# A change to a kernel

A Trainium2 kernel in raw Bass. Each change is traced through the code before it is run; then its result is given, and at the end why.

## The inputs

From the reference program:

~~~python
kernel_name = 'mk_prb_d4_jaxref_r8_b79cc8'
~~~

The reference program's inputs, by name, type and shape:

~~~text
L0_attn_x: float32 [16, 256, 128]
L0_attn_Wq: float32 [128, 128]
L0_attn_bq: float32 [128]
L0_attn_Wk: float32 [128, 128]
L0_attn_bk: float32 [128]
L0_attn_Wv: float32 [128, 128]
L0_attn_bv: float32 [128]
L0_attn_Wp: float32 [128, 128]
L0_attn_bp: float32 [128]
L0_ffn_kernel: bfloat16 [128, 128]
L0_ffn_input_scale: float32 [1]
L0_ffn_kernel_scale: float32 [1]
L0_ffn_bias: bfloat16 [128]
L1_attn_Wq: float32 [128, 128]
L1_attn_Wk: float32 [128, 128]
L1_attn_Wv: float32 [128, 128]
L1_attn_Wo: float32 [128, 128]
L1_attn_norm_w: float32 [16]
L1_ffn_U1: float32 [128, 32]
L1_ffn_V1: float32 [32, 512]
L1_ffn_b1: float32 [512]
L1_ffn_U2: float32 [512, 32]
L1_ffn_V2: float32 [32, 128]
L1_ffn_b2: float32 [128]
L2_attn_Wq: float32 [512, 128]
L2_attn_Wk: float32 [512, 128]
L2_attn_Wv: float32 [1024, 128]
L2_ffn_Wq: float32 [128, 128]
L2_ffn_routers: float32 [255, 128]
L2_ffn_leaf_keys: float32 [256, 128]
L2_ffn_leaf_values: float32 [256, 128]
L2_ffn_Wout_w: float32 [128, 128]
L2_ffn_Wout_b: float32 [128]
L3_attn_ln_g: float32 [128]
L3_attn_ln_b: float32 [128]
L3_attn_in_proj_w: float32 [512, 128]
L3_attn_conv_w: float32 [256, 4]
L3_attn_conv_b: float32 [256]
L3_attn_x_proj_w: float32 [40, 256]
L3_attn_dt_proj_w: float32 [256, 8]
L3_attn_dt_proj_b: float32 [256]
L3_attn_A_log: float32 [256, 16]
L3_attn_D: float32 [256]
L3_attn_out_proj_w: float32 [128, 256]
L3_attn_res_scale: float32 []
L3_ffn_Wqkv: float32 [6, 128, 3072]
L3_ffn_q_scale: float32 [6, 64]
L3_ffn_k_scale: float32 [6, 64]
L3_ffn_Wo: float32 [6, 1024, 128]
L3_ffn_ln_g: float32 [6, 128]
L3_ffn_ln_b: float32 [6, 128]
L3_ffn_W1: float32 [6, 128, 682]
L3_ffn_b1: float32 [6, 682]
L3_ffn_W2: float32 [6, 341, 128]
L3_ffn_b2: float32 [6, 128]
~~~

## The kernel

This version passes the check below. Parts that the changes do not touch are left out, as marked.

~~~python
import numpy as np
import concourse.bass as bass
from concourse import mybir
from contextlib import ExitStack
F32 = mybir.dt.float32
BF16 = mybir.dt.bfloat16
I32 = mybir.dt.int32
ALU = mybir.AluOpType
ACT = mybir.ActivationFunctionType
AX = mybir.AxisListType
P = 128
NSEQ, SEQ = 16, 256
# ... lines 13 to 21 left out
        self.sem, self.per = sem, per
    def at(self, i, k=0):
        return self.sem, self.per * i + k + 1
# ... lines 25 to 32 left out
class Kernel:
# ... lines 34 to 37 left out
    def sb(self, name, shape, dt=F32):
        return self.part.buffers.enter_context(self.nc.sbuf_tensor(f"{self.part.tag}_{name}", shape, dt))
    def signals(self, *names):
        made = []
        for name in names:
            name, _, per = name.partition(":")
            made.append(Signal(self.part.sems.enter_context(self.nc.semaphore(f"{self.part.tag}_{name}")), int(per or 1)))
        self.part.raised += made
        return made
# ... lines 47 to 79 left out
        self.Z = self.sb("z", [P, NSEQ, SEQ + 1])
        self.ident = self.sb("ident", [P, P])
        self.identb = self.sb("identb", [P, P], BF16)
        self.PS = self.part.sems.enter_context(nc.psum_tensor("ps", [P, 8, 512], F32))
# ... lines 84 to 102 left out
    def L0(self):
        nc, d, PS, ident = self.nc, self.d, self.PS, self.ident
        H, HD = 16, 8
        RG, NM = 4, 4
        RW = P // RG
        UN, QB = 6, 3
# ... lines 109 to 134 left out
        xnT = self.sb("xnT", [P, 2, SEQ])
# ... lines 136 to 148 left out
        qk_mm, v_mm, q_in, k_in, v_in = self.signals("qk_mm", "v_mm", "q_in", "k_in", "v_in")
# ... lines 150 to 152 left out
        o_in, l_mm, l_ln, l_inv, o_norm, p_mm, x_done = self.signals("o_in", "l_mm", "l_ln", "l_inv", "o_norm", "p_mm", "x_done")
# ... lines 154 to 173 left out
        NW = 0
# ... lines 175 to 180 left out
        for to, fr in ((hmask[:, :], d["c_head16"]), (spare[:, :], d["c_spare"]), (cmask[:, :], d["c_causal"]), (keep01[:, :], d["c_causal01"]),
# ... lines 182 to 184 left out
            nc.scalar.dma_start(to, fr).then_inc(got_w.sem, 16)
            NW += 1
        for to, fr in ((fbias[:, :], row(d["L0_ffn_bias"], P)), (lsel[:, :], d["c_lsel"]), (wp[:, :, :], d["L0_attn_Wp_T"])):
            nc.sync.dma_start(to, fr).then_inc(got_w.sem, 16)
# ... lines 189 to 221 left out
        def seq(s):
            return 0 <= s < NSEQ
# ... lines 224 to 229 left out
        def pe(k):
            p = nc.tensor
            def tx(s):
# ... lines 233 to 235 left out
                if s:
                    p.wait_ge(*q_in.at(s - 1))
                    p.wait_ge(*k_in.at(s - 1))
# ... lines 239 to 247 left out
            def vp(s):
# ... lines 249 to 255 left out
                mm.then_inc(v_mm.sem)
# ... lines 257 to 276 left out
            def turn(s, j, n):
# ... lines 278 to 286 left out
            def both(s, j):
                a, t = seq(s + 1), seq(s)
                if a:
                    p.wait_ge(*q_in.at(s + 1))
                    p.wait_ge(*k_in.at(s + 1))
# ... lines 292 to 323 left out
            def turn_max(s):
# ... lines 325 to 327 left out
                p.wait_ge(*v_in.at(s))
                p.transpose(PS[:, 6, SEQ:SEQ + P], mxe[:, 0, :], ident[:, :])
                p.transpose(PS[:, 6, SEQ + P:2 * SEQ], mxe[:, 1, :], ident[:, :]).then_inc(m_turned.sem)
            def values(s, k):
# ... lines 332 to 336 left out
                p.wait_ge(*v_in.at(s))
# ... lines 338 to 350 left out
            def sl(s):
# ... lines 352 to 354 left out
                if s:
                    p.wait_ge(*x_done.at(s - 1))
                p.matmul(PS[:, 7, :], lsel[:, :], ob[:, :], start=True, stop=True).then_inc(l_mm.sem)
            def project(s):
                if not seq(s):
                    return
                p.wait_ge(*o_norm.at(s))
                p.wait_ge(*l_inv.at(s))
                for t in range(TILES):
                    for a in range(2):
                        mm = p.matmul(PS[:, 7, t * P:(t + 1) * P], rl[:, a * SEQ + t * P:a * SEQ + t * P + P], wp[:, a, :], start=(a == 0), stop=(a == 1))
                mm.then_inc(p_mm.sem)
            if k == NSEQ:
                values(k - 1, 2)
                p.wait_ge(*q_in.at(NSEQ - 1))
                p.wait_ge(*k_in.at(NSEQ - 1))
# ... lines 371 to 395 left out
        def act(k):
# ... lines 397 to 411 left out
            def xt(s):
# ... lines 413 to 415 left out
                if s >= 2:
                    a.wait_ge(*v_mm.at(s - 2))
                    a.wait_ge(*qk_mm.at(s - 2))
                    a.wait_ge(*xb_in.at(s - 2))
                a.activation(xnT[:, s % 2, :], PS[:, 5, 0:SEQ], ACT.Copy).then_inc(xnT_in.sem)
            def cast(s):
# ... lines 422 to 426 left out
                a.activation(xb[:, :], xnT[:, s % 2, :], ACT.Copy).then_inc(xb_in.sem)
            def scaled(s):
# ... lines 429 to 433 left out
                a.activation(yb[:, :, :].rearrange("p t d -> p (t d)"), PS[:, 6, 0:SEQ], ACT.Copy, scale=ssc[:, :]).then_inc(y_scaled.sem)
            def masked(s, n):
                if not seq(s):
                    return
                to, done = ((qm, q_in), (km, k_in))[n]
# ... lines 439 to 451 left out
            def out(s):
# ... lines 453 to 458 left out
                a.activation(ob[:, :], PS[:, 4, :], ACT.Copy).then_inc(o_in.sem)
# ... lines 460 to 496 left out
        def dve(k):
# ... lines 498 to 522 left out
            def value(s):
                if not seq(s):
                    return
                v.wait_ge(*v_mm.at(s))
# ... lines 527 to 532 left out
                op.then_inc(v_in.sem)
            def top(s, j):
# ... lines 535 to 540 left out
                to = mxe[:, t, :].rearrange("p (i v d) -> p i v d", v=NM, d=HD)[:, 2 * g:2 * g + 2, :, 0]
# ... lines 542 to 560 left out
            def residual(s):
# ... lines 562 to 565 left out
                v.tensor_tensor(self.tiles(s), self.tiles(s), PS[:, 7, 0:SEQ].rearrange("p (t d) -> p t d", t=TILES), ALU.add).then_inc(x_done.sem)
# ... lines 567 to 640 left out
        self.part.x_done = x_done
# ... lines 642 to 651 left out
        for engine in (nc.tensor, nc.scalar, nc.gpsimd):
# ... lines 653 to 659 left out
    def L1(self):
        nc, d, PS, ident = self.nc, self.d, self.PS, self.ident
        H, HD = 8, 16
        RG, NM = 4, 2
# ... lines 664 to 688 left out
        NW = 0
# ... lines 690 to 692 left out
        for to, fr in [(hmask[:, :], d["c_head8"]), (keep[:, :], d["c_causal01"]), (b1[:, :], d["L1_ffn_b1_T"]),
# ... lines 694 to 698 left out
            nc.sync.dma_start(to, fr).then_inc(got_w.sem, 16)
# ... lines 700 to 716 left out
        qk_mm, v_mm, q_in, k_in, k0_in, v_in, st_mm, state_in = self.signals("qk_mm", "v_mm", "q_in", "k_in", "k0_in", "v_in", "st_mm", "state_in")
        scored, s_kept, o_mm, o_sq, m2_in, ms_mm, ms_ln, ms_rs, oT_in = self.signals(
            "scored", "s_kept:2", "o_mm", "o_sq", "m2_in", "ms_mm", "ms_ln", "ms_rs", "oT_in")
        r_mm, r_in, h_mm, h_gelu, r2_mm, r2_in, p_mm, x_done = self.signals("r_mm", "r_in", "h_mm", "h_gelu", "r2_mm", "r2_in", "p_mm", "x_done")
        def rows(i):
            return slice(RW * i, RW * i + RW)
        def seq(s):
            return 0 <= s < NSEQ
        def pe(k):
            p = nc.tensor
            def tx(s):
# ... lines 728 to 730 left out
                if s:
                    p.wait_ge(*q_in.at(s - 1))
                    p.wait_ge(*k_in.at(s - 1))
                p.transpose(PS[:, 5, 0:P], xn[:, 0, :], ident[:, :])
                p.transpose(PS[:, 5, P:SEQ], xn[:, 1, :], ident[:, :]).then_inc(xn_turned.sem)
            def qk(s):
# ... lines 737 to 739 left out
                for n in range(2):
                    mm = p.matmul(PS[:, 5, n * SEQ:(n + 1) * SEQ], wt[:, n, :], xnT[:, :], start=True, stop=True)
                mm.then_inc(qk_mm.sem)
            def vk(s):
# ... lines 744 to 746 left out
                if s:
                    p.wait_ge(*r_in.at(s - 1))
                for t in range(TILES):
                    p.matmul(PS[:, 6, t * P:(t + 1) * P], xnT[:, t * P:(t + 1) * P], wt[:, 2, :], start=True, stop=True)
                p.matmul(PS[:, 6, SEQ:SEQ + P], xnT[:, 0:P], wt[:, 1, :], start=True, stop=True).then_inc(v_mm.sem)
            def state(s):
# ... lines 753 to 755 left out
                p.wait_ge(*v_in.at(s))
                p.matmul(PS[:, 6, 0:2 * P], k0[:, s % 2, :], v0[:, s % 2, :], start=True, stop=True).then_inc(st_mm.sem)
            def low(s):
# ... lines 759 to 762 left out
                p.matmul(PS[:, 6, 0:SEQ], u1[:, :, :].rearrange("p c r -> p (c r)"), xnT[:, :], start=True, stop=True).then_inc(r_mm.sem)
            def scores(s):
# ... lines 765 to 767 left out
                p.wait_ge(*q_in.at(s))
                p.wait_ge(*k_in.at(s))
# ... lines 770 to 777 left out
            def hidden(s):
                if not seq(s):
                    return
                p.wait_ge(*r_in.at(s))
# ... lines 782 to 785 left out
            def low2(s):
# ... lines 787 to 789 left out
                if s:
                    p.wait_ge(*x_done.at(s - 1))
# ... lines 792 to 794 left out
            def values(s):
# ... lines 796 to 800 left out
                p.wait_ge(*v_in.at(s))
                p.wait_ge(*q_in.at(s))
# ... lines 803 to 805 left out
                p.matmul(PS[:, 4, P:SEQ], sbd[:, 0, :], qT[:, b, P:SEQ], start=True, stop=False, skip_group_check=True)
                p.matmul(PS[:, 4, SEQ + P:2 * SEQ], sbd[:, 1, :], qT[:, b, P:SEQ], start=False, stop=False, skip_group_check=True)
                for t in range(TILES):
                    for u in range(NM):
                        for i in range(RG):
                            p.matmul(PS[rows(i), 4, t * P:(t + 1) * P], vz[:, b, t, i, u * RW:(u + 1) * RW], sT[:, i, u, t * P:(t + 1) * P],
                                     start=False, stop=True, skip_group_check=True)
                        for i in range(RG):
                            mm = p.matmul(PS[rows(i), 4, SEQ + t * P:SEQ + (t + 1) * P], onz[:, u, :], sT[:, i, u, t * P:(t + 1) * P],
                                          start=False, stop=True, skip_group_check=True)
# ... lines 816 to 824 left out
            def project(s):
                if not seq(s):
                    return
                p.wait_ge(*oT_in.at(s))
                p.wait_ge(*r2_in.at(s))
                p.wait_ge(*ms_ln.at(s))
                for t in range(TILES):
                    o = PS[:, 7, t * P:(t + 1) * P]
                    p.matmul(o, oT[:, t * P:(t + 1) * P], wt[:, 3, :], start=True, stop=False)
                    mm = p.matmul(o, qr[:, t * P:(t + 1) * P], v2[:, :], start=False, stop=True)
                mm.then_inc(p_mm.sem)
            if k == NSEQ:
                p.wait_ge(*r_in.at(NSEQ - 1))
# ... lines 838 to 840 left out
                project(k - 1)
# ... lines 842 to 844 left out
            project(k - 1)
# ... lines 846 to 853 left out
        def act(k):
# ... lines 855 to 869 left out
            def xt(s):
# ... lines 871 to 873 left out
                if s:
                    a.wait_ge(*v_mm.at(s - 1))
                    a.wait_ge(*qk_mm.at(s - 1))
                    a.wait_ge(*r_mm.at(s - 1))
                a.activation(xnT[:, :], PS[:, 5, 0:SEQ], ACT.Copy).then_inc(xnT_in.sem)
            def queries(s):
# ... lines 880 to 885 left out
                a.activation(qT[:, s % 2, :], PS[:, 5, 0:SEQ], ACT.Copy).then_inc(q_in.sem)
            def keys(s):
# ... lines 888 to 892 left out
                for u in range(NM):
                    op = a.activation(km[:, s % 2, u, :], PS[:, 5, SEQ:2 * SEQ], ACT.Copy, scale=mask[:, u:u + 1])
                op.then_inc(k_in.sem)
            def first_tile(s):
                if not seq(s):
                    return
                a.wait_ge(*v_mm.at(s))
                if s >= 2:
                    a.wait_ge(*st_mm.at(s - 2))
                a.activation(v0[:, s % 2, 0:P], PS[:, 6, 0:P], ACT.Copy)
                a.activation(k0[:, s % 2, :], PS[:, 6, SEQ:SEQ + P], ACT.Copy).then_inc(k0_in.sem)
            def low_in(s):
                if not seq(s):
                    return
                a.wait_ge(*r_mm.at(s))
                if s:
                    a.wait_ge(*h_mm.at(s - 1))
                a.activation(pr[:, :], PS[:, 6, 0:SEQ], ACT.Copy).then_inc(r_in.sem)
# ... lines 911 to 955 left out
        def dve(k):
# ... lines 957 to 971 left out
            def value(s):
                if not seq(s):
                    return
                v.wait_ge(*v_mm.at(s))
# ... lines 976 to 981 left out
                op.then_inc(v_in.sem)
# ... lines 983 to 1013 left out
            def residual(s):
# ... lines 1015 to 1018 left out
                v.tensor_tensor(self.tiles(s), self.tiles(s), PS[:, 7, 0:SEQ].rearrange("p (t d) -> p t d", t=TILES), ALU.add).then_inc(x_done.sem)
# ... lines 1020 to 1065 left out
        before = self.parts[0].x_done
# ... lines 1067 to 1072 left out
        xnT = self.Z[:, 0, 1:]
        qT = self.Z[:, 1:3, 1:]
        km = self.Z[:, 3:7, 1:].rearrange("p (b u) n -> p b u n", u=NM)
        sT = self.Z[:, 7:15, 1:].rearrange("p (i u) n -> p i u n", u=NM)
        k0 = self.Z[:, 15, 1:].rearrange("p (b n) -> p b n", b=2)
        nc.tensor.wait_ge(*w_ready.all(0))
        nc.scalar.wait_ge(*w_ready.all(0))
        self.part.turn = {"pe": pe, "act": act, "dve": dve, "pool": pool}
# ... lines 1081 to 1087 left out
        self.part.x_done = x_done
# ... lines 1089 to 1094 left out
    def L2(self):
        nc, d, PS, ident = self.nc, self.d, self.PS, self.ident
        H, R = 8, 64
        G, UN = 4, 4
        PAIRS = H // 2
        LEAVES, DEPTH = 256, 8
        GATES = LEAVES - 1
        wq = self.sb("wq", [P, H * R])
        wk = self.sb("wk", [P, H * R])
        wv = self.sb("wv", [P, H * P])
        fq = self.sb("fq", [P, P])
        rt = self.sb("rt", [P, GATES])
        lv = self.sb("lv", [P, 2, P])
        wo = self.sb("wo", [P, P])
        bo = self.sb("bo", [P, P])
        xn = self.sb("xn", [P, TILES, P])
# ... lines 1111 to 1130 stand in the diff
            return RN * (s if x[0] == "S" else s - 1) + RING.index(x)
        def pair(n):
            return PS[:, 2 * (n % 2):2 * (n % 2) + 2, :]
        def wait_pair(p, n):
            n -= 2
            while n >= -RN:
                x = RING[n % RN]
                s = n // RN + (x[0] != "S")
                if 0 <= s < NSEQ:
                    p.wait_ge(*(s_sub.at(s, int(x[1])) if x[0] == "S" else q_in.at(s) if x == "Q" else k_in.at(s) if x == "K" else v_in.at(s, int(x[1]))))
                    return
                n -= 2
        def seq(s):
            return 0 <= s < NSEQ
        def head(u, x):
# ... lines 1146 to 1170 stand in the diff
                    return
                p.wait_ge(*level.at(s, DEPTH - 1))
                p.wait_ge(*g_exp.at(s))
                for c in range(2):
# ... lines 1175 to 1187 stand in the diff
                n = slot(s, "Q")
                p.wait_ge(*xnT_in.at(s))
                wait_pair(p, n)
                for c in range(PAIRS):
                    mm = p.matmul(pair(n)[:, c // 2, c % 2 * SEQ:(c % 2 + 1) * SEQ], wq[:, c * P:(c + 1) * P], xnT[:, s % 2, :], start=True, stop=True)
                mm.then_inc(q_mm.sem)
            def keys(s):
# ... lines 1195 to 1199 left out
                for c in range(PAIRS):
                    mm = p.matmul(pair(n)[:, c // 2, c % 2 * SEQ:(c % 2 + 1) * SEQ], wk[:, c * P:(c + 1) * P], xnT[:, s % 2, :], start=True, stop=True)
                mm.then_inc(k_mm.sem)
            def values(s, t):
# ... lines 1204 to 1208 left out
                for c in range(2):
                    mm = p.matmul(pair(n)[:, c, :], xnT[:, s % 2, t * P:t * P + P], wv[:, c * 512:(c + 1) * 512], start=True, stop=True)
                mm.then_inc(v_mm.sem)
            def scores(s, u):
# ... lines 1213 to 1215 left out
                p.wait_ge(*q_in.at(s))
                p.wait_ge(*k_in.at(s))
# ... lines 1218 to 1223 left out
            def turn_p(s, u):
# ... lines 1225 to 1231 left out
                for c in range(2 * G):
                    mm = p.transpose(PS[:, 4 + c // 4, (c % 4) * P:(c % 4 + 1) * P], sm[:, u, c // 2, (c % 2) * P:(c % 2) * P + P], ident[:, :])
                mm.then_inc(p_turned.sem)
            def weighted(s, u):
                if not seq(s):
                    return
                p.wait_ge(*pT_in.at(s, u))
                if u == 0:
                    p.wait_ge(*v_in.all(s))
                    if s:
                        p.wait_ge(*x_done.at(s - 1))
# ... lines 1243 to 1256 stand in the diff
                p.wait_ge(*s_sub.all(NSEQ - 1))
                p.wait_ge(*v_in.all(NSEQ - 1))
# ... lines 1259 to 1266 stand in the diff
            weighted(k - 1, 2)
# ... lines 1268 to 1284 stand in the diff
            turn_p(k, 3)
        def act(k):
            a = nc.scalar
            def ln(s):
                if not seq(s):
                    return
# ... lines 1291 to 1298 left out
                if s:
                    a.wait_ge(*xn_out.all(s - 1))
                a.activation(rs[:, :, 0], ls[:, :, 0], ACT.Exp, scale=-0.5).then_inc(rstd.sem)
            def xt(s):
                if not seq(s):
                    return
# ... lines 1305 to 1319 stand in the diff
                a.wait_ge(*g_mm.at(s))
                if s:
                    a.wait_ge(*level.all(s - 1))
                a.activation(gates, PS[:, 6, :].rearrange("p (t n) -> p t n", t=TILES)[:, :, 0:GATES], ACT.Exp, scale=-1.0).then_inc(g_exp.sem)
            def gate_ln(s):
                if not seq(s):
# ... lines 1326 to 1329 left out
                if not seq(s):
                    return
                a.wait_ge(*g_ln.at(s))
                a.activation(gates, gates, ACT.Exp, scale=-1.0).then_inc(g_right.sem)
            def lturned(s):
                if not seq(s):
# ... lines 1336 to 1350 stand in the diff
                    a.wait_ge(*scored.all(s - 2))
                a.activation(to[:, s % 2, :, :].rearrange("p c n -> p (c n)"), pair(slot(s, x)).rearrange("p b n -> p (b n)"), ACT.Copy).then_inc(done.sem)
            def qtake(s):
                if not seq(s):
                    return
                taken(s, qT, q_mm, q_in, "Q")
            def ktake(s):
                if not seq(s):
                    return
                taken(s, kT, k_mm, k_in, "K")
            def vtake(s, t):
                if not seq(s):
                    return
                a.wait_ge(*v_mm.at(s, t))
                if s >= 2:
                    a.wait_ge(*o_mm.all(s - 2))
                a.activation(vv[:, s % 2, t, :], pair(slot(s, f"V{t}")).rearrange("p b n -> p (b n)"), ACT.Copy).then_inc(v_in.sem)
# ... lines 1368 to 1372 left out
            def pturned(s, u):
# ... lines 1374 to 1377 left out
                    a.wait_ge(*o_mm.at(s, u - 2))
                elif s:
                    a.wait_ge(*o_mm.at(s - 1, u + 2))
                a.activation(pT[:, u % 2, :], PS[:, 4:6, :].rearrange("p b k -> p (b k)"), ACT.Copy).then_inc(pT_in.sem)
            if k == NSEQ:
                pturned(k - 1, 2)
# ... lines 1384 to 1399 stand in the diff
            root(k + 2)
            exponent(k, 3)
            qtake(k + 1)
            gate_ln(k + 1)
            pturned(k, 1)
            gate_inv(k + 1)
            ktake(k + 1)
            vtake(k + 1, 0)
        def dve(k):
# ... lines 1409 to 1428 left out
            def below(s, u):
# ... lines 1430 to 1434 left out
                v.tensor_tensor(sm[:, u, :, :], pair(slot(s, f"S{u}")).rearrange("p b (i k) -> p (b i) k", k=SEQ),
                                mx[:, u, :].unsqueeze(2).broadcast_to((P, G, SEQ)), ALU.subtract).then_inc(s_sub.sem)
# ... lines 1437 to 1446 left out
            def share(s, u):
# ... lines 1448 to 1450 left out
                v.tensor_tensor(sm[:, u, :, :], sm[:, u, :, :], sl[:, u, :].unsqueeze(2).broadcast_to((P, G, SEQ)), ALU.mult).then_inc(s_dve.sem)
            def residual(s):
                if not seq(s):
                    return
                v.wait_ge(*w_mm.at(s))
                v.wait_ge(*o_mm.all(s))
                v.wait_ge(*x_kept.at(s))
                v.tensor_tensor(self.tiles(s), self.tiles(s), PS[:, 7, 0:SEQ].rearrange("p (t d) -> p t d", t=TILES), ALU.add).then_inc(x_done.sem)
# ... lines 1459 to 1485 left out
        def pool(k):
# ... lines 1487 to 1501 left out
            def shared(s, u):
# ... lines 1503 to 1505 left out
                g.tensor_tensor(sm[:, u, :, :], sm[:, u, :, :], sl[:, u, :].unsqueeze(2).broadcast_to((P, G, SEQ)), ALU.mult).then_inc(s_pool.sem)
            def left(s):
# ... lines 1508 to 1512 left out
                g.tensor_scalar(gl[:, :, 0:GATES], gates, -1.0, 1.0, ALU.mult, ALU.add).then_inc(g_left.sem)
            def tree(s, levels):
                if not seq(s):
                    return
                for lev in levels:
                    n = 2 ** lev
                    to = lp[(lev + 1) % 2] if lev < DEPTH - 1 else leaf
                    dst = to[:, :, 0:2 * n].rearrange("p t (n two) -> p t n two", two=2)
# ... lines 1521 to 1526 left out
                    if lev == DEPTH - 1 and s:
                        g.wait_ge(*l_turned.at(s - 1))
# ... lines 1529 to 1542 left out
        before = self.parts[1].x_done
        nc.vector.wait_ge(*before.at(3))
        nc.gpsimd.wait_ge(*before.at(3))
        for k in range(-3, -1):
            act(k)
            dve(k)
            pool(k)
        held, self.part.buffers = self.part.buffers, self.part.late
        xnT = self.sb("xnT", [P, 2, SEQ])
# ... lines 1552 to 1558 stand in the diff
        nc.tensor.wait_ge(got_w.sem, 8 * 16)
        nc.gpsimd.wait_ge(got_w.sem, 8 * 16)
        self.part.turn = {"pe": pe, "act": act, "dve": dve, "pool": pool}
        yield
        sm = self.sb("sm", [P, UN, G, SEQ])
        pT = self.sb("pT", [P, 2, 2 * G * P])
        mx = self.sb("mx", [P, UN, G])
        sl = self.sb("sl", [P, UN, G])
        self.part.buffers = held
# ... lines 1568 to 1574 stand in the diff
            act(k)
            dve(k)
            pool(k)
            self.between(2, k)
    def L3a(self):
        nc, d, PS, Z, ident = self.nc, self.d, self.PS, self.Z, self.ident
        CH, NS, TAPS, DR = 2, 16, 4, 8
        G = 4
        UN = CH * NS // G
# ... lines 1584 to 1586 left out
        ON_POOL = (0, 4)
# ... lines 1588 to 1599 left out
        wo = self.sb("wo", [P, CH, P])
# ... lines 1601 to 1605 left out
        zero = self.sb("zero", [P, G, 1])
# ... lines 1607 to 1614 left out
        got_w, zeroed, a_exp, made = self.signals("got_w", "zeroed", "a_exp", "made:8")
# ... lines 1616 to 1624 left out
        for to, fr in ((wi[:, :], d[pre + "in_proj_w_T"]), (cwr[:, :, :].rearrange("p t e -> p (t e)"), row(d[pre + "conv_w_T"].rearrange("t e -> (t e)"), TAPS * CH * P)),
# ... lines 1626 to 1629 left out
                       (wo[:, :, :], d[pre + "out_proj_w_T"]), (res[:, :], row(d[pre + "res_scale"], 1))):
            nc.sync.dma_start(to, fr).then_inc(got_w.sem, 16)
# ... lines 1632 to 1657 left out
        st_in, mv_in, lnv, rstd, rsq, lnv2, rstd2, xn_out, xm_out, x_kept = self.signals(
            "st_in:2", "mv_in:2", "lnv", "rstd", "rsq", "lnv2:2", "rstd2", "xn_out:2", "xm_out:2", "x_kept")
        xn_turned, z_put, xm_turned, xmT_in = self.signals("xn_turned", "z_put:2", "xm_turned", "xmT_in")
        conv, x_exp, x_ln, x_sig, x_act = self.signals("conv", "x_exp", "x_ln", "x_sig", "x_act")
        z_mm, z_exp, z_ln, z_sig, z_act = self.signals("z_mm", "z_exp", "z_ln", "z_sig", "z_act")
        xd_mm, xd_in, rows_out, got_b, got_c, dt_mm = self.signals("xd_mm", "xd_in", "rows_out:16", "got_b:16", "got_c:16", "dt_mm")
        de_abs, de_exp, de_ln, dt_in, dx_in = self.signals("de_abs", "de_exp", "de_ln", "dt_in", "dx_in")
        decay, dbx, scan, hc_dve, hc_pool, y_mm = self.signals(
            f"decay:{UN}", f"dbx:{UN}", f"scan:{UN}", f"hc_dve:{len(ON_DVE)}", f"hc_pool:{len(ON_POOL)}", f"y_mm:{UN // 2}")
        y_z, o_mm, x_done = self.signals("y_z", "o_mm", "x_done")
# ... lines 1668 to 1674 left out
        def seq(s):
            return 0 <= s < NSEQ
# ... lines 1677 to 1691 left out
        def pe(k):
# ... lines 1693 to 1720 left out
            def zp(s):
# ... lines 1722 to 1726 left out
                if s >= 2:
                    p.wait_ge(*x_done.at(s - 2))
# ... lines 1729 to 1747 left out
            def ys(s, u):
# ... lines 1749 to 1754 left out
                for g in range(G):
                    mm = p.matmul(PS[:, 0, :].rearrange("p (c n) -> p c n", c=CH), ident[:, :], hc[:, u % 2, :, g, :],
                                  start=(u == 0 and g == 0), stop=(CH * u + CH == UN and g == G - 1))
# ... lines 1758 to 1762 left out
            def om(s):
# ... lines 1764 to 1768 left out
                for t in range(TILES):
                    for c in range(CH):
                        mm = p.matmul(PS[:, 3, t * P:t * P + P], yT[:, c, t * P:t * P + P], wo[:, c, :], start=(c == 0), stop=(c == CH - 1))
# ... lines 1772 to 1783 left out
        def act(k):
# ... lines 1785 to 1821 left out
            def zc(s, c):
# ... lines 1823 to 1825 left out
                a.activation(Z[halves[c], s, c:c + SEQ], PS[halves[c], 1, 0:SEQ], ACT.Copy).then_inc(z_put.sem)
# ... lines 1827 to 1868 left out
            def xdc(s):
# ... lines 1870 to 1875 left out
                a.activation(xd[0:ON, :], PS[0:ON, 1, 0:SEQ], ACT.Copy).then_inc(xd_in.sem)
# ... lines 1877 to 1893 left out
            def decays(s, j):
# ... lines 1895 to 1903 left out
                a.activation(pair(j)[:, :, 0:1], zero[:, :, :], ACT.Copy)
                for g in range(G):
                    n = u * G + g
# ... lines 1907 to 1934 left out
        def dve(k):
# ... lines 1936 to 1975 left out
            def scanned(s, j):
# ... lines 1977 to 1986 left out
                to = hs[:, :, :] if j in ON_POOL else pair(j)
                v.tensor_tensor_scan(flat(to), flat(pair(j)), flat(db_x[:, (UN * s + j) % NX, :, :]), 0.0, ALU.mult, ALU.add).then_inc(scan.sem)
            def hd(s, j):
# ... lines 1990 to 1998 left out
                v.tensor_tensor(hc[:, u % 2, c, :, :], pair(j), Cs[:, s % 2, u * G:(u + 1) * G, :], ALU.mult).then_inc(hc_dve.sem)
# ... lines 2000 to 2007 left out
            def xf(s):
# ... lines 2009 to 2013 left out
                v.scalar_tensor_tensor(x, PS[:, 3, 0:SEQ], res[:, :], x, ALU.mult, ALU.add).then_inc(x_done.sem)
# ... lines 2015 to 2037 left out
        def pool(k):
# ... lines 2039 to 2071 left out
            def driven(s, j):
# ... lines 2073 to 2081 left out
                g.tensor_tensor(db_x[:, (UN * s + j) % NX, :, :], dx[:, s % 2, c, :].unsqueeze(1).broadcast_to((P, G, SEQ)),
                                Bs[:, s % 2, u * G:(u + 1) * G, :], ALU.mult).then_inc(dbx.sem)
            def hp(s, j):
# ... lines 2085 to 2093 left out
                g.tensor_tensor(hc[:, u % 2, c, :, :], hs[:, :, :], Cs[:, s % 2, u * G:(u + 1) * G, :], ALU.mult).then_inc(hc_pool.sem)
# ... lines 2095 to 2110 left out
        before = self.parts[2].x_done
# ... lines 2112 to 2119 left out
        self.part.turn = {"pe": pe, "act": act, "dve": dve, "pool": pool}
# ... lines 2121 to 2140 left out
    def L3f(self):
        nc, d, PS, Z, ident = self.nc, self.d, self.PS, self.Z, self.ident
        DEPTH, H, HD, WIN = 6, 16, 64, 32
        INNER = H * HD
        KEYS = 2 * WIN
        PAIRS = H // 2
        NW = P // WIN
# ... lines 2148 to 2153 left out
        FINAL = NSEQ // 2
        pre = "L3_ffn_"
        wqkv = self.sb("wqkv", [P, 3 * INNER])
        wo = self.sb("wo", [P, PAIRS // 2, 2, P])
# ... lines 2158 to 2187 left out
        def at(name, l):
            return d[pre + name][l:l + 1]
# ... lines 2190 to 2193 left out
        def load_wo(l):
            for r in range(2):
                for c in range(PAIRS // 2):
                    nc.sync.dma_start(wo[r * HD:(r + 1) * HD, c, :, :], at("Wo", l).rearrange("a (c r h e) n -> (a c) r e h n", r=2, h=2, e=HD)[c, r]).then_inc(got_wo.sem, 16)
# ... lines 2198 to 2202 left out
        def load_small(l):
            def put(to, fr):
                nc.sync.dma_start(to, fr).then_inc(got_small.sem, 16)
# ... lines 2206 to 2212 left out
        def load_scales(l, queue):
            for n, w in enumerate(("q_scale", "k_scale")):
                queue.dma_start(qks[:, l % 2, 2 * n, :], at(w, l).broadcast_to((P, HD))).then_inc(got_scales.sem, 16)
                for half in range(2):
                    to, fr = half * HD // 2, (1 - half) * HD // 2
                    queue.dma_start(qks[:, l % 2, 2 * n + 1, to:to + HD // 2], at(w, l)[:, fr:fr + HD // 2].broadcast_to((P, HD // 2))).then_inc(got_scales.sem, 16)
# ... lines 2219 to 2273 left out
        p_turned, pT_in, o_mm, oT_in, w_mm, z_attn = self.signals("p_turned:2", "pT_in:2", "o_mm:2", "oT_in:2", "w_mm", "z_attn")
        c_mm, c_sq, v_mm, v_ln, v_rs, fn_n, fn_in = self.signals("c_mm", "c_sq", "v_mm", "v_ln", "v_rs", "fn_n", "fn_in")
        g_mm, g_in, a_mm, h_in, f_mm, z_out = self.signals("g_mm:3", "g_in:3", "a_mm:3", "h_in:3", "f_mm", "z_out")
        z_turned, x_done, stored = self.signals(f"z_turned:{FINAL}", f"x_done:{FINAL}", f"stored:{16 * FINAL}")
        def sp(k):
            s = nc.sync
            l = k // NSEQ
            if 0 <= k < N:
# ... lines 2282 to 2287 left out
                for n, (part, shift, half, w) in enumerate(pieces):
# ... lines 2289 to 2292 left out
                    to = vw[half * HD + part:half * HD + part + WIN, k % 2, w + shift:w + shift + NW * (e - 1) + 1:NW, :]
                    s.dma_start(to, v2[w * WIN:(w + 1) * WIN, k % 2, 0:e, half, :]).then_inc(landed.sem, 16)
# ... lines 2295 to 2300 left out
            for l in range(DEPTH - 1):
# ... lines 2302 to 2307 left out
                if k == last(l) + 2:
                    s.wait_ge(*w_mm.at(last(l)))
                    load_wo(l + 1)
                if k == last(l) + 3:
                    s.wait_ge(*a_mm.at(last(l) // 2, 2))
                    load_w1(l + 1)
                    s.wait_ge(*f_mm.at(last(l) // 2))
                    load_w2(l + 1)
        def pe(i):
            p = nc.tensor
            def project(u, x):
                if not 0 <= u < N:
                    return
                j, t, l = RING.index(x), int(x[1]), u // NSEQ
                before = RING[j - 3]
                if j >= 3 or u:
                    v = u if j >= 3 else u - 1
                    if before[0] == "v":
                        p.wait_ge(*v_out.at(v, VV.index(before)))
                    else:
                        p.wait_ge(*normed.at(v, QK.index(before)))
                if j == 0 and l:
                    p.wait_ge(*z_out.at((u - NSEQ) // 2))
                if x[0] == "v":
                    half = "ab".index(x[2])
                    w = wqkv[:, 2 * INNER:].rearrange("p (a h e) -> p h a e", h=2, e=HD)[:, half, :, :]
                    if u % NSEQ == 0 and t == 0:
                        p.wait_ge(*got_v.all(l))
                else:
                    c = "qk".index(x[0]) * 2 + "ab".index(x[2])
                    w = wqkv[:, c * UNIT:(c + 1) * UNIT]
                    if u % NSEQ == 0 and t == 0:
                        p.wait_ge(*got_qk[c].all(l))
                p.matmul(PS[:, j % 3, :], Z[:, u % NSEQ, t * P:t * P + P], w, start=True, stop=True).then_inc(proj.sem)
                if u >= 4:
                    p.addr_align(BLOCK, offset=PLACE[x][u % 2], max_nops=16)
# ... lines 2344 to 2397 left out
            def project_out(u):
# ... lines 2399 to 2406 left out
                mm.then_inc(w_mm.sem)
            def centre(u):
# ... lines 2409 to 2411 left out
                p.matmul(PS[:, 4, SEQ:2 * SEQ], cmat[:, :], Z[:, u % NSEQ, 0:SEQ], start=True, stop=True).then_inc(c_mm.sem)
            def variance(u):
# ... lines 2414 to 2416 left out
                p.matmul(PS[:, 5, 0:SEQ], mean[:, :], xq[:, :], start=True, stop=True).then_inc(v_mm.sem)
            def ffn_gate(u, c):
# ... lines 2419 to 2428 left out
                p.matmul(PS[0:m, FB[c], :], w1[:, DI + o:DI + o + m], fn[:, :], start=True, stop=True).then_inc(g_mm.sem)
# ... lines 2430 to 2435 left out
            def ffn_out(u):
# ... lines 2437 to 2443 left out
                mm.then_inc(f_mm.sem)
            def turn_back(u, pairs):
                if u != N - 1:
                    return
                for y in pairs:
# ... lines 2449 to 2451 left out
                    if y >= 2:
                        p.wait_ge(*x_done.at(0, y - 2))
# ... lines 2454 to 2526 left out
        def act(i):
# ... lines 2528 to 2547 left out
            def value(u, x):
# ... lines 2549 to 2555 left out
                a.activation(v2[:, u % 2, int(x[1]), "ab".index(x[2]), :], PS[:, j % 3, :], ACT.Copy).then_inc(v_out.sem)
# ... lines 2557 to 2585 left out
            def output(u, t):
# ... lines 2587 to 2589 left out
                if u:
                    a.wait_ge(*w_mm.at(u - 1))
                a.activation(oT[:, t, :, :, :, :].rearrange("p c w h q -> p (c w h q)"), PS[:, 4:6, :].rearrange("p b n -> p (b n)"), ACT.Copy).then_inc(oT_in.sem)
            def centred(u):
# ... lines 2594 to 2596 left out
                if u:
                    a.wait_ge(*v_mm.at(u - 1))
                a.activation(xq[:, :], PS[:, 4, SEQ:2 * SEQ], ACT.Square).then_inc(c_sq.sem)
            def root(u):
                if not 0 <= u < N:
                    return
                a.wait_ge(*v_mm.at(u))
# ... lines 2604 to 2618 left out
            def gelu(u, c):
# ... lines 2620 to 2624 left out
                a.wait_ge(*g_mm.at(i, c))
                if i:
                    a.wait_ge(*f_mm.at(i - 1))
# ... lines 2628 to 2699 left out
        def dve(i):
# ... lines 2701 to 2761 left out
            def residual(u):
                if not 0 <= u < N:
                    return
                v.wait_ge(*w_mm.at(u))
                for r, c in halves:
                    z = Z[r, u % NSEQ, c:c + SEQ]
# ... lines 2768 to 2780 left out
            def ffn_done(u):
                if not 0 <= u < N or u % 2 == 0:
                    return
                v.wait_ge(*f_mm.at(u // 2))
                for r, c in halves:
                    for q in range(2):
                        z = Z[r, u % NSEQ - 1 + q, c:c + SEQ]
                        op = v.scalar_tensor_tensor(z, PS[r, 6, q * SEQ:(q + 1) * SEQ], b2[r, u // NSEQ % 2, :], z, ALU.add, ALU.add)
                op.then_inc(z_out.sem)
            def land(u, pairs):
                if u != N - 1:
                    return
                for y in pairs:
# ... lines 2794 to 2796 left out
                    v.tensor_tensor(x, x, z, ALU.add).then_inc(x_done.sem)
# ... lines 2798 to 2941 left out
        for y in range(FINAL):
            t = slice(2 * TILES * y, 2 * TILES * (y + 1))
            nc.sync.wait_ge(*x_done.at(0, y))
# ... lines 2945 to 2969 left out
def laid_out(x):
    def turn(a):
        return a.T
    def cols(n):
        return lambda a: a.reshape(n, -1, *a.shape[1:]).swapaxes(0, 1)
    def cols_t(n):
        return lambda a: a.T.reshape(n, -1, a.shape[0]).swapaxes(0, 1)
    def padded(a):
        to = np.zeros((4, 2, 16, 2, a.shape[0]), a.dtype)
        to[:, :, :8] = a.T.reshape(4, 2, 2, 8, -1).transpose(0, 2, 3, 1, 4)
# ... lines 2980 to 2986 stand in the diff
    return {(k + "_T" if k in how else k): how.get(k, lambda a: a)(np.asarray(v)) for k, v in x.items()
            if k != "L2_ffn_leaf_keys"}
def kernel(**inputs):
    import concourse.bacc as _bacc
    from concourse.bass_utils import run_bass_kernel_spmd as _run
    nc = _bacc.Bacc("TRN2", target_bir_lowering=False, num_devices=1)
# ... lines 2993 to 3002 left out
~~~

## The check

Each version is built for the chip and then run in the instruction-level simulator with its race detector on. The run must end, and the outputs must be finite and agree with the reference within bounds. A version can fail by a data race, a semaphore race, a deadlock, NaN or inf, wrong values, a read of memory that it has not written, or a refusal by the build. The simulator fills memory that was never written with NaN and refuses most reads of bytes that still belong to an earlier tile.

## Change 1, to the kernel above

~~~diff
--- before.py
+++ after.py
@@ -1111,20 +1111,21 @@
         st, mv, ls, rs = self.norm_buffers("ln")
         (got_w,) = self.signals("got_w")
         yield
-        for to, fr in ((wq[:, :], d["L2_attn_Wq_T"]), (wk[:, :], d["L2_attn_Wk_T"]), (wv[:, :], d["L2_attn_Wv_T"]), (fq[:, :], d["L2_ffn_Wq_T"]),
-                       (rt[:, :], d["L2_ffn_routers_T"]), (lv[:, :, :], d["L2_ffn_leaf_values"].rearrange("(c p) d -> p c d", p=P)),
+        for to, fr in ((wq[:, :], d["L2_attn_Wq_T"]), (wk[:, :], d["L2_attn_Wk_T"]), (wv[:, :], d["L2_attn_Wv_T"]), (fq[:, :], d["L2_ffn_Wq"]),
+                       (rt[:, :], d["L2_ffn_routers_T"]), (lv[:, :, :], d["L2_ffn_leaf_values_T"].rearrange("d (c p) -> d c p", p=P)),
                        (wo[:, :], d["L2_ffn_Wout_w_T"]), (bo[:, :], row(d["L2_ffn_Wout_b"], P))):
             nc.sync.dma_start(to, fr).then_inc(got_w.sem, 16)
         yield
         yield
         st_in, mv_in, lnv, rstd, xn_out, xn_turned, xnT_in, x_kept = self.signals(
             "st_in:2", "mv_in:2", "lnv", "rstd", "xn_out:2", "xn_turned", "xnT_in", "x_kept")
-        q_mm, k_mm, v_mm, f_mm, q_in, k_in, v_in, f_in = self.signals("q_mm", "k_mm", "v_mm:2", "f_mm", "q_in", "k_in", "v_in:2", "f_in")
+        q_mm, k_mm, v_mm, q_in, k_in, v_in = self.signals("q_mm", "k_mm", "v_mm:2", "q_in", "k_in", "v_in:2")
+        folded_mm, rt_in, lv_in = self.signals("folded_mm", "rt_in", "lv_in")
         scored, s_max, s_sub, s_exp, s_sum, s_inv, p_turned, pT_in, o_mm = self.signals(
             *(f"{n}:{UN}" for n in ("scored", "s_max", "s_sub", "s_exp", "s_sum", "s_inv", "p_turned", "pT_in", "o_mm")))
         s_pool, s_dve = self.signals("s_pool:2", "s_dve:2")
         g_mm, g_exp, g_ln, g_right, g_left, level = self.signals("g_mm", "g_exp", "g_ln", "g_right", "g_left", f"level:{DEPTH}")
-        l_turned, lT_in, r_mm, r_in, w_mm, x_done = self.signals("l_turned", "lT_in", "r_mm", "r_in", "w_mm", "x_done")
+        l_turned, lT_in, w_mm, x_done = self.signals("l_turned", "lT_in", "w_mm", "x_done")
         RING = ('S0', 'S1', 'S2', 'S3', 'Q', 'K', 'V0', 'V1')
         RN = len(RING)
         def slot(s, x):
@@ -1146,25 +1147,27 @@
             return G * (u % 2) + 2 * (x % 2) + x // 2
         def pe(k):
             p = nc.tensor
+            def folded():
+                p.matmul(PS[:, 5, 0:GATES], fq[:, :], rt[:, :], start=True, stop=True)
+                for c in range(2):
+                    mm = p.matmul(PS[:, 5, SEQ + c * P:SEQ + (c + 1) * P], lv[:, c, :], wo[:, :], start=True, stop=True)
+                mm.then_inc(folded_mm.sem)
             def tx(s):
                 if not seq(s):
                     return
                 p.wait_ge(*xn_out.all(s))
                 if s:
-                    p.wait_ge(*r_in.at(s - 1))
+                    p.wait_ge(*lT_in.at(s - 1))
                 p.transpose(PS[:, 6, 0:P], xn[:, 0, :], ident[:, :])
                 p.transpose(PS[:, 6, P:SEQ], xn[:, 1, :], ident[:, :]).then_inc(xn_turned.sem)
-            def fproj(s):
+            def gproj(s):
                 if not seq(s):
                     return
                 p.wait_ge(*xnT_in.at(s))
-                p.matmul(PS[:, 6, 0:SEQ], fq[:, :], xnT[:, s % 2, :], start=True, stop=True).then_inc(f_mm.sem)
-            def gproj(s):
-                if not seq(s):
-                    return
-                p.wait_ge(*f_in.at(s))
+                if s == 0:
+                    p.wait_ge(*rt_in.at(0))
                 for t in range(TILES):
-                    mm = p.matmul(PS[:, 6, t * SEQ:t * SEQ + GATES], fqT[:, t * P:t * P + P], rt[:, :], start=True, stop=True)
+                    mm = p.matmul(PS[:, 6, t * SEQ:t * SEQ + GATES], xnT[:, s % 2, t * P:t * P + P], rt[:, :], start=True, stop=True)
                 mm.then_inc(g_mm.sem)
             def leaves(s):
                 if not seq(s):
@@ -1175,13 +1178,6 @@
                     for t in range(TILES):
                         mm = p.transpose(PS[:, 6, (c * 2 + t) * P:(c * 2 + t + 1) * P], leaf[:, t, c * P:c * P + P], ident[:, :])
                 mm.then_inc(l_turned.sem)
-            def rproj(s):
-                if not seq(s):
-                    return
-                p.wait_ge(*lT_in.at(s))
-                for c in range(2):
-                    mm = p.matmul(PS[:, 6, 0:SEQ], lv[:, c, :], lpT[:, c, :], start=(c == 0), stop=(c == 1))
-                mm.then_inc(r_mm.sem)
             def queries(s):
                 if not seq(s):
                     return
@@ -1243,14 +1239,17 @@
                 for c in range(2 * G):
                     h = head(u, c // 2)
                     mm = p.matmul(PS[:, 7, u // 2 * P:(u // 2 + 1) * P], pT[:, u % 2, c * P:c * P + P], vv[:, s % 2, c % 2, h * P:(h + 1) * P],
-                                  start=(u == 0 and c == 0), stop=False, skip_group_check=True)
+                                  start=(u == 0 and c == 0), stop=(u % 2 == 1 and c == 2 * G - 1), skip_group_check=True)
                 mm.then_inc(o_mm.sem)
             def project(s):
                 if not seq(s):
                     return
-                p.wait_ge(*r_in.at(s))
+                p.wait_ge(*lT_in.at(s))
+                if s == 0:
+                    p.wait_ge(*lv_in.at(0))
                 for t in range(TILES):
-                    mm = p.matmul(PS[:, 7, t * P:(t + 1) * P], rT[:, t * P:t * P + P], wo[:, :], start=False, stop=True, skip_group_check=True)
+                    for c in range(2):
+                        mm = p.matmul(PS[:, 7, t * P:(t + 1) * P], lpT[:, c, t * P:t * P + P], lv[:, c, :], start=False, stop=False, skip_group_check=True)
                 mm.then_inc(w_mm.sem)
             if k == NSEQ:
                 weighted(k - 1, 1)
@@ -1259,8 +1258,9 @@
                 self.ahead(3, "pe", -2)
                 weighted(k - 1, 2)
                 weighted(k - 1, 3)
-                project(k - 1)
                 return
+            if k == -1:
+                folded()
             scores(k, 0)
             scores(k, 1)
             weighted(k - 1, 1)
@@ -1268,17 +1268,15 @@
             scores(k, 2)
             leaves(k)
             weighted(k - 1, 3)
-            rproj(k)
-            project(k - 1)
             scores(k, 3)
             tx(k + 1)
             turn_p(k, 0)
-            fproj(k + 1)
             queries(k + 1)
             gproj(k + 1)
             turn_p(k, 1)
             weighted(k, 0)
             keys(k + 1)
+            project(k)
             values(k + 1, 0)
             turn_p(k, 2)
             values(k + 1, 1)
@@ -1305,15 +1303,12 @@
                 a.wait_ge(*xn_turned.at(s))
                 if s >= 2:
                     a.wait_ge(*v_mm.all(s - 2))
-                    a.wait_ge(*f_mm.at(s - 2))
+                    a.wait_ge(*g_mm.at(s - 2))
                 a.activation(xnT[:, s % 2, :], PS[:, 6, 0:SEQ], ACT.Copy).then_inc(xnT_in.sem)
-            def fturned(s):
-                if not seq(s):
-                    return
-                a.wait_ge(*f_mm.at(s))
-                if s:
-                    a.wait_ge(*g_mm.at(s - 1))
-                a.activation(fqT[:, :], PS[:, 6, 0:SEQ], ACT.Copy).then_inc(f_in.sem)
+            def folded():
+                a.wait_ge(*folded_mm.at(0))
+                a.activation(rt[:, :], PS[:, 5, 0:GATES], ACT.Copy).then_inc(rt_in.sem)
+                a.activation(lv[:, :, :], PS[:, 5, SEQ:2 * SEQ].rearrange("p (c n) -> p c n", c=2), ACT.Copy).then_inc(lv_in.sem)
             def gate_exp(s):
                 if not seq(s):
                     return
@@ -1336,15 +1331,8 @@
                     return
                 a.wait_ge(*l_turned.at(s))
                 if s:
-                    a.wait_ge(*r_mm.at(s - 1))
+                    a.wait_ge(*w_mm.at(s - 1))
                 a.activation(lpT[:, :, :], PS[:, 6, :].rearrange("p (c n) -> p c n", c=2), ACT.Copy).then_inc(lT_in.sem)
-            def rturned(s):
-                if not seq(s):
-                    return
-                a.wait_ge(*r_mm.at(s))
-                if s:
-                    a.wait_ge(*w_mm.at(s - 1))
-                a.activation(rT[:, :], PS[:, 6, 0:SEQ], ACT.Copy).then_inc(r_in.sem)
             def taken(s, to, mm, done, x):
                 a.wait_ge(*mm.at(s))
                 if s >= 2:
@@ -1384,16 +1372,16 @@
                 self.ahead(3, "act", -2)
                 pturned(k - 1, 3)
                 return
+            if k == -1:
+                folded()
             pturned(k - 1, 2)
             vtake(k, 1)
             pturned(k - 1, 3)
             exponent(k, 0)
             exponent(k, 1)
             lturned(k)
-            rturned(k)
             xt(k + 1)
             exponent(k, 2)
-            fturned(k + 1)
             ln(k + 2)
             pturned(k, 0)
             gate_exp(k + 1)
@@ -1552,7 +1540,6 @@
         qT = self.sb("qT", [P, 2, PAIRS, SEQ])
         kT = self.sb("kT", [P, 2, PAIRS, SEQ])
         vv = self.sb("vv", [P, 2, TILES, H * P])
-        fqT = self.sb("fqT", [P, SEQ])
         gt = self.sb("gt", [P, TILES, LEAVES])
         gl = self.sb("gl", [P, TILES, LEAVES])
         gates = gt[:, :, 0:GATES]
@@ -1568,7 +1555,6 @@
         lp = [self.Z[:, 11 + n, 1:].rearrange("p (t n) -> p t n", t=TILES) for n in range(2)]
         leaf = self.Z[:, 13:15, 1:]
         lpT = self.Z[:, 9:11, 1:]
-        rT = self.Z[:, 15, 1:]
         self.part.x_done = x_done
         for k in range(0, NSEQ + 1):
             pe(k)
@@ -2980,7 +2966,7 @@
         return to.reshape(P, 2, -1)
     how = {f"L{n}_attn_{w}": turn for n, ws in ((0, ("Wq", "Wk", "Wv", "Wp")), (1, ("Wq", "Wk", "Wv", "Wo")),
                                                   (2, ("Wq", "Wk", "Wv"))) for w in ws}
-    how.update(L0_attn_Wp=padded, L1_ffn_b1=cols(4), L2_ffn_Wq=turn, L2_ffn_routers=turn, L2_ffn_Wout_w=turn,
+    how.update(L0_attn_Wp=padded, L1_ffn_b1=cols(4), L2_ffn_routers=turn, L2_ffn_leaf_values=turn, L2_ffn_Wout_w=turn,
                L3_attn_in_proj_w=turn, L3_attn_x_proj_w=cols_t(2), L3_attn_dt_proj_w=turn,
                L3_attn_out_proj_w=cols_t(2), L3_attn_conv_w=turn,
                L3_attn_A_log=cols(2), L3_attn_D=cols(2))
~~~

### Trace

1. Hunks in order.
   - Loads: `fq` from untransposed `L2_ffn_Wq`; `lv` from `L2_ffn_leaf_values_T` as `d c p`; still eight DMAs.
   - Signals: `f_mm`, `f_in`, `r_mm`, `r_in` go; `folded_mm`, `rt_in`, `lv_in` come.
   - PE: `folded()` into bank 5; `tx` waits `lT_in`; `fproj` and `rproj` go; `gproj` reads `xnT`; `project` reads `lpT` and `lv` into bank 7.
   - `stop` in `weighted`; the tail `project(k - 1)` goes; `project(k)` stands after `keys(k + 1)`; `folded()` runs at k=-1.
   - ACT: `xt` waits `g_mm`; `fturned` and `rturned` go; `folded` overwrites `rt` and `lv`; `lturned` waits `w_mm`.
   - Buffers `fqT` and `rT` go; `laid_out` turns leaf values, no longer Wq.

2. Gate algebra. Matmul gives lhsT.T @ rhs. Before: Wq @ xnT, then its transpose @ R.T, which is xn Wq.T R.T. Now `p.matmul(PS[:, 5, 0:GATES], fq[:, :], rt[:, :]` with `fq` = Wq gives Wq.T R.T, [128, 255]. `xnT[:, s % 2, t * P:t * P + P]` as lhsT then gives xn Wq.T R.T. Equal.

3. Leaf algebra. `lv[:, c, :]` now holds [d, p] for leaf c*128+p. With `wo` as rhs the product is leaf_values_c @ Wout.T, [p, 128]. `project` sums over c of `lpT[:, c, tokens].T @ lv[:, c, :]`, the same sum over 256 leaves. The old `lv` was [p, c, d] with the same (c p) split, so `lpT` matches it. The bias `bo` is untouched.

4. Names. The dict comprehension keeps unlisted keys bare, so `L2_ffn_Wq` exists, and `L2_ffn_leaf_values=turn` yields the `_T` name with shape [128, 256]. `rearrange("d (c p) -> d c p")` gives [128, 2, 128], the shape of `lv`. The DMA count stays 8, matching `got_w.sem, 8 * 16`.

5. Do the pe(-1) and act(-1) turns run at all? The printed part-2 loops cover act in range(-3, -1) and all engines from 0. `tx(0)` and `xt(0)` stand only in turn -1, so the passing version had to run that turn on both engines, from a line left out of L1. At k=-1 the earlier calls return on `seq`, so PE issues `folded()` directly before `tx(0)`, and ACT issues its `folded()` directly before `xt(0)`. PE needs nothing from ACT between, so the new wait `folded_mm.at(0)` cannot close a circle: any wait ahead of `tx(0)` was already ahead of ACT's `xn_turned` wait.

6. Is bank 5 free then? L2's turn -1 formerly used bank 6 and the pairs in banks 0-3, so bank 5 is new there, while L1's tail may still run. In L1, bank 5 holds the `tx` and `qk` outputs. Its readers end with `q_in` and `k_in`; L1 `scores(15)` on PE waits `q_in.at(s)` and `k_in.at(s)`, before turn 16. L1's own `tx` rewrites bank 5 after only those waits plus the unseen xn one. Several L1 matmul lines (`hidden`, `low2`) are left out; the printed waits place `low2` with bank 7, and nothing printed puts another tenant in bank 5.

7. Next writer of bank 5: `turn_p(0, 0)`, banks 4 and 5. ACT's `folded` reads bank 5 twice. The second read raises `lv_in`, waited for only by `project(0)`, which comes after `turn_p(0, 0)`. Can the transposes overtake that read? They need the softmax of unit 0, made by ACT's `exponent(0, 0)`, queued after `folded`. Earlier still, `queries(0)` output reaches `scores(0, 0)` through `q_in`, an ACT instruction also issued after both copies. The Trainium skill states that ScalarE's queue is strict FIFO; the completion of `q_in`'s activation therefore stands behind both copies.

8. Overwrite of `rt` and `lv` in place. `folded_mm` sits on the last of three matmuls; the skill says MATMULs start and complete in program order, so all reads are over. PE waited got_w before that, so the DMA writes are also earlier. The next readers, `gproj(0)` and `project(0)`, wait `rt_in` and `lv_in`; later ones follow on PE. Reading PSUM fp32 into SBUF is legal on ACT, and 255 columns fit the bank.

9. Bank 6 through a middle trip, k=5. `leaves(5)` writes after `g_exp.at(5)`; `lturned(5)` reads and raises `lT_in` 6; `tx(6)` waits `lT_in.at(5)`; `xt(6)` reads and raises `xnT_in`; `gproj(6)` waits it and writes columns 0-254 and 256-510; `gate_exp(6)` reads after `g_mm`; `leaves(6)` waits it. Each reader is closed before the next writer. The removed `f_in` and `r_in` guarded only accesses that no longer exist.

10. `xnT` slots: `xt(6)` overwrites slot 0, last used by seq 4. Readers are q, k, v and gates; `v_mm.all(4)` lies after `queries`, `gproj` and `keys` on PE, and `g_mm.at(4)` is added. Closed twice over.

11. `lpT`: `lturned(6)` waits `w_mm.at(5)`, raised by `project(5)`, issued in turn 5. `project(5)` needs `lT_in(5)`, which ACT issues before `xt(6)`, and PE already passed it at `tx(6)`. For k=15 `tx(16)` returns, but `project(15)` itself waits `lT_in`. No circle.

12. Bank 7 bits. `weighted(k, 0)` starts with start=True at u=0, c=0, clearing the whole bank's bits after `x_done.at(k-1)`. It fills columns 0-127. `project(k)` follows: t=0 adds; t=1 finds clear bits at c=0, overwrites, then adds at c=1. `weighted(k, 1)` adds to 0-127, units 2 and 3 add to 128-255. No second start comes. Did the move put `project` ahead of that start? The order `weighted(k, 0)`, `keys(k + 1)`, `project(k)` says no. `stop` has no effect in hardware.

13. `residual(s)` waits `w_mm.at(s)` and `o_mm.all(s)`, hence the last unit although `project` is no longer last. At k=16 the loop finishes units 1-3 of seq 15; `w_mm(15)` came in turn 15.

14. Leftovers: printed lines name no `fqT`, `rT`, `f_in` or L2 `r_in` after the change. One-shot signals have a precedent in `w_ready` and `zeroed`. Semaphores fall by one and SBUF shrinks by `fqT`. PE instruction positions move before L3f's `addr_align(..., max_nops=16)`; its behaviour when the distance exceeds 16 is not visible.

15. Nothing printed breaks. The riskiest access is the fold into bank 5 during L1's tail, closed by `p.wait_ge(*k_in.at(s))` in L1 `scores`; its later reuse is closed by ACT order ahead of `q_in`. The forecast is that the version passes, with residual doubt over the left-out L1 lines and the alignment call.

Verdict before the run: it passes the check (chance of passing: 86 in 100).

### Result

The version passed the check. It also gave the right result on a Trainium2 chip.

## Why change 1 passed

A near version failed with a data race:

~~~text
PsumBankConflict: PSUM bank conflict (core 0): Activation READ(ps) and the earlier PE WRITE(ps) both use PSUM bank 5, partitions 0-31, and nothing orders them: the earlier instruction is PE instruction #3199 and engine Activation is only synchronized with PE instructions through #3197.
Prior Instruction I-8510 :  PE Matmult out=[dt.float32@ps_set+2944:[[4096, 128], [1, 128]]] in=[dt.float32@L2_wo_set:[[128, 128], [1, 128]], dt.float32@L2_lv_set+128:[[256, 128], [1, 128]]] start_tensor_calc=True stop_tensor_calc=True tile_size=(128, 128) tile_position=(0, 0)  update:S[L2_folded_mm]++1
[cut]
~~~

From that version to this one:

~~~diff
--- before.py
+++ after.py
@@ -1121,5 +1121,5 @@
             "st_in:2", "mv_in:2", "lnv", "rstd", "xn_out:2", "xn_turned", "xnT_in", "x_kept")
         q_mm, k_mm, v_mm, q_in, k_in, v_in = self.signals("q_mm", "k_mm", "v_mm:2", "q_in", "k_in", "v_in:2")
-        folded_mm, rt_in, lv_in = self.signals("folded_mm:2", "rt_in", "lv_in")
+        folded_mm, rt_in, lv_in = self.signals("folded_mm", "rt_in", "lv_in")
         scored, s_max, s_sub, s_exp, s_sum, s_inv, p_turned, pT_in, o_mm = self.signals(
             *(f"{n}:{UN}" for n in ("scored", "s_max", "s_sub", "s_exp", "s_sum", "s_inv", "p_turned", "pT_in", "o_mm")))
@@ -1149,5 +1149,5 @@
             p = nc.tensor
             def folded():
-                p.matmul(PS[:, 5, 0:GATES], fq[:, :], rt[:, :], start=True, stop=True).then_inc(folded_mm.sem)
+                p.matmul(PS[:, 5, 0:GATES], fq[:, :], rt[:, :], start=True, stop=True)
                 for c in range(2):
                     mm = p.matmul(PS[:, 5, SEQ + c * P:SEQ + (c + 1) * P], lv[:, c, :], wo[:, :], start=True, stop=True)
@@ -1307,7 +1307,6 @@
                 a.activation(xnT[:, s % 2, :], PS[:, 6, 0:SEQ], ACT.Copy).then_inc(xnT_in.sem)
             def folded():
-                a.wait_ge(*folded_mm.at(0, 0))
+                a.wait_ge(*folded_mm.at(0))
                 a.activation(rt[:, :], PS[:, 5, 0:GATES], ACT.Copy).then_inc(rt_in.sem)
-                a.wait_ge(*folded_mm.at(0, 1))
                 a.activation(lv[:, :, :], PS[:, 5, SEQ:2 * SEQ].rearrange("p (c n) -> p c n", c=2), ACT.Copy).then_inc(lv_in.sem)
             def gate_exp(s):
~~~

The easiest place to break is the pair of ACT copies out of PSUM bank 5 in `folded()`. PE runs three matmuls into that bank: one into columns 0-254 and two into 256-383 and 384-511. Only the last carries `mm.then_inc(folded_mm.sem)`, and ACT reads nothing before `a.wait_ge(*folded_mm.at(0))`. The Trainium skill's PSUM page says to guard by bank × quadrant, not by address, and its TensorE page says matmuls complete in program order. One increment on the last matmul therefore covers all three.

The near version raised `folded_mm` after the first matmul too and let ACT copy `rt` after `folded_mm.at(0, 0)`. The columns were disjoint, but the bank was the same. The message's PE write starts at element 2944 = 5·512 + 384, the `c == 1` matmul, PE #3199. ACT was synchronized only through #3197, so #3197 is likely the first matmul. The reader is cut from the message; it is likely the `rt` copy, since the `lv` copy waited for `folded_mm.at(0, 1)`. The near version on a chip: not run; the skill page says such an overlap raises `PSUM_COLLISION` and can return wrong data.

The trace in hindsight. The forecast was right. Step 8 holds the deciding line, `folded_mm` "sits on the last of three matmuls", but uses it only to show that the reads of `rt` and `lv` are over. It never states that ACT's first copy would conflict with the two later writes to the same bank. The last step names the L1 tail as riskiest instead, so the real risk is closed in fact, not in reasoning. Steps 5 and 6 rest on left-out L1 lines, step 14 on the unseen alignment behaviour; the clean run settles these doubts for this version in the simulator, and the correct chip result agrees. Steps 7, 9, 11 and 12 recount correctly.

To carry over. When several matmuls share a PSUM bank and another engine copies from it, check that the waits ahead of the reader's first copy cover every matmul into that bank × quadrant that does not itself wait for the copy, even where the columns are disjoint.
